# A change to a kernel

A Trainium2 kernel in Tile. Each change is traced through the code before it is run; then its result is given, and at the end why.

## The inputs

From the reference program:

~~~python
kernel_name = 'mk_flamingo_gated_d1_seqx_r4_399f49'
~~~

The reference program's inputs, by name, type and shape:

~~~text
x: float32 [8, 512, 256]
ctx_768: float32 [8, 1024, 192]
mask_BxS_bf1: bool [8, 512]
mask_BxS2_bf1: bool [8, 1024]
g_xattn: float32 [1]
g_ffn: float32 [1]
L0_xattn_Wq: float32 [256, 128]
L0_xattn_Wk: float32 [192, 128]
L0_xattn_Wv: float32 [192, 256]
L0_xattn_W_film_in: float32 [256, 512]
L0_xattn_b_film_in: float32 [512]
L0_xattn_W_film_out: float32 [256, 512]
L0_xattn_b_film_out: float32 [512]
L0_xattn_g_norm_in: float32 [256]
L0_xattn_b_norm_in: float32 [256]
L0_xattn_g_norm_out: float32 [256]
L0_xattn_b_norm_out: float32 [256]
L0_xattn_g_ffn: float32 [256]
L0_xattn_b_ffn: float32 [256]
L0_xattn_W1: float32 [256, 1024]
L0_xattn_b1: float32 [1024]
L0_xattn_W2: float32 [1024, 256]
L0_xattn_b2: float32 [256]
L0_xattn_log_dt: float32 [256]
L0_xattn_A_re: float32 [256, 64]
L0_xattn_A_im: float32 [256, 64]
L0_xattn_C_re: float32 [256, 64]
L0_xattn_C_im: float32 [256, 64]
L0_xattn_D_skip: float32 [256]
L0_xattn_mod_gate: float32 []
L0_ffn_gate_w: float32 [256, 8]
L0_ffn_sh_gate: float32 [256, 512]
L0_ffn_sh_up: float32 [256, 512]
L0_ffn_sh_down: float32 [512, 256]
L0_ffn_rt_gate: float32 [8, 256, 512]
L0_ffn_rt_up: float32 [8, 256, 512]
L0_ffn_rt_down: float32 [8, 512, 256]
~~~

## The kernel

This version passes the check below. Parts that the changes do not touch are left out, as marked.

~~~python
import math
from functools import partial
from contextlib import ExitStack
import numpy as np
import concourse.bass as bass
import concourse.tile as tile
from concourse import mybir
from concourse.masks import make_identity
from concourse._compat import with_exitstack
F32 = mybir.dt.float32
BF16 = mybir.dt.bfloat16
U8 = mybir.dt.uint8
U32 = mybir.dt.uint32
I32 = mybir.dt.int32
AF = mybir.ActivationFunctionType
ALU = mybir.AluOpType
AX = mybir.AxisListType
PSUM = bass.MemoryType.PSUM
P = 128
EPS = 1e-5
NEG = -1e30
TAKEN = -3e38
EPS32 = 2.0 ** -23
MAGIC = 12582912.0
PI_IN = 3.1415925
C1 = 6.28125
C2 = 2.0 * math.pi - C1
NA, NCC = 16, 32
DC = 32
HOP = {"PE": 0.28, "DVE": 0.15, "ACT": 0.22, "POOL": 0.18, "SP": 0.1, "DMA": 0.1}
TABLES = {"Exp": "e", "Tanh": "e", "Gelu": "g", "Silu": "s", "Sin": "t"}
class Op:
    __slots__ = ("i", "eng", "fn", "cost", "lat", "table", "acc", "succ", "npred", "est", "tiles", "end", "start", "what", "k")
class Plan:
    def __init__(self, nc):
        self.nc = nc
        self.ops = []
        self.noting = False
        self.lead = 0
        self.seen = {}
        self.tiles = {}
        self.queues = {}
    def engine(self, name, real):
        plan = self
        class Proxy:
            def __getattr__(self, method):
                f = getattr(real, method)
                def call(*args, **kw):
                    if not plan.noting:
                        return f(*args, **kw)
                    plan.note(name, method, partial(f, *args, **kw), args, kw)
                return call
        return Proxy()
# ... lines 54 to 64 left out
        row = 1
        for n in list(t.shape)[1:]:
            row *= n
        p0, lo = divmod(ap.offset, row)
# ... lines 69 to 104 left out
    def note_dma(self, eng, fn, out, ins, whole=False):
        if not self.noting:
            return fn()
        op = Op()
        op.eng, op.fn, op.table, op.cost = eng, fn, None, 0.9
        op.what = ("dma", out.tensor.name if hasattr(out, "tensor") else out.name)
        op.lat = 2.9 + self.width(out) * P * 4 / WIRE
        self.add(op, ins, [out], whole)
# ... lines 113 to 147 left out
    def width(v):
        n = 1
        for k in list(v.shape)[1:]:
            n *= k
        return n
    def add(self, op, ins, outs, whole=False):
# ... lines 154 to 157 left out
        for writes, aps in ((False, ins), (True, outs)):
            for ap in aps:
# ... lines 160 to 174 left out
                else:
                    rs.append((p0, p1, lo, hi, op.i))
                meta = getattr(t, "tag_meta", None)
                if meta is not None:
# ... lines 179 to 190 left out
    def order(self):
# ... lines 192 to 194 left out
        wire = 0.0
        left = {t: len(v[1]) for t, v in self.tiles.items()}
        last = {t: 0.0 for t in self.tiles}
        slots = {}
# ... lines 199 to 203 left out
        def offer(op):
            op.npred -= 1
            if op.npred == 0:
                avail[op.eng].append(op)
        for op in ops:
            op.npred += 1 + len(op.tiles)
        def grant(q):
            s = slots[id(q)]
            while s and q[2] < len(q[1]):
                t = q[1][q[2]]
                q[2] += 1
                at = min(s)
                s.remove(at)
                for i in self.tiles[t][1]:
                    ops[i].est = max(ops[i].est, at)
                    offer(ops[i])
# ... lines 220 to 224 left out
        while len(done) < total:
# ... lines 226 to 263 left out
            for t in o.tiles:
                left[t] -= 1
                last[t] = max(last[t], fin)
                if left[t] == 0:
                    q = self.tiles[t][0]
                    slots[id(q)].append(last[t] + 0.15)
# ... lines 270 to 273 left out
    def ahead(self, gen, lead):
        while True:
            self.lead = lead
            end = next(gen, StopIteration) is StopIteration
            self.lead = 0
            if end:
                return
            yield
    def issue(self, tc):
        self.noting = False
        ET = mybir.EngineType
        with tc.manual_schedule(engines={ET.PE, ET.DVE, ET.Activation, ET.Pool, ET.SP}):
            for o in self.order():
                o.fn()
SLOW = 1.1
SWITCH = 100
WIRE = 350e3
NPREP = 13
LEAD_A, LEAD_P = 0, 0
BETWEEN = 3
def bc(ap, axis, n):
    ap = ap.unsqueeze(axis)
    shape = list(ap.shape)
    shape[axis] = n
    return ap.broadcast_to(shape)
@with_exitstack
def tile_kernel(ctx: ExitStack, tc: tile.TileContext, a: dict, out: bass.AP):
    nc = tc.nc
    x, cx = a["x"], a["ctx_768"]
    B, T, D = x.shape
    G, DV = cx.shape[1:]
    H, DH = 4, 32
    KTOP = 32
    HID = a["L0_xattn_W1"].shape[1]
    NST = a["L0_xattn_A_re"].shape[1]
    NE, _, NI = a["L0_ffn_rt_gate"].shape
    NT, NG, DK = T // P, G // P, DV // 2
    ND, NH, NIC, NF = D // P, HID // P, NI // P, T // P
    L = T // 2
    NL, NFFT = L // P, 2 * L
    SCALE = 1.0 / float(np.sqrt(np.float32(DH)))
    CAP = B * T + P
    DX = D + 1
    NBLK = B * T // P + NE - 1
    FIRST = 1
    TAKE = {b: NF for b in range(FIRST + 1, B - 1)}
    TAKE[FIRST] = NF * (FIRST + 1) - 5
    TAKE[B - 1] = NBLK - 1 - sum(TAKE.values())
    const = ctx.enter_context(tc.tile_pool(name="const", bufs=1))
    wpool = ctx.enter_context(tc.tile_pool(name="wpool", bufs=5))
    pa = ctx.enter_context(tc.tile_pool(name="pa", bufs=1))
    pk = ctx.enter_context(tc.tile_pool(name="pk", bufs=2))
    pq = ctx.enter_context(tc.tile_pool(name="pq", bufs=4))
    pr = ctx.enter_context(tc.tile_pool(name="pr", bufs=1))
    dr = ctx.enter_context(tc.tile_pool(name="dr", bufs=1, space=bass.MemoryType.DRAM))
    ps_sc = ctx.enter_context(tc.tile_pool(name="ps_sc", bufs=1, space=PSUM))
    ps_ac = ctx.enter_context(tc.tile_pool(name="ps_ac", bufs=1, space=PSUM))
    ps_mm = ctx.enter_context(tc.tile_pool(name="ps_mm", bufs=4, space=PSUM))
    ctx.enter_context(nc.allow_non_contiguous_dma(reason="small vectors"))
    plan = Plan(nc)
    V, S, GP, TE, SY = (plan.engine(n, e) for n, e in (
# ... lines 335 to 337 left out
    def bank(name):
        return ps_mm.tile([P, 512], F32, tag="mm", name=name)
    ident = const.tile([P, P], F32, name="ident")
    make_identity(nc, ident)
    ones = const.tile([P, P], F32, name="ones")
    V.memset(ones, 1.0)
    ones16 = const.tile([P, P], BF16, name="ones16")
    V.memset(ones16, 1.0)
    before16 = const.tile([P, P], BF16, name="before16")
    V.memset(before16, 1.0)
    GP.affine_select(before16, before16, pattern=[[1, P]], compare_op=ALU.is_gt, fill=0.0,
                     base=0, channel_multiplier=-1)
    plan.noting = True
    mhalf = const.tile([P, NT], F32, name="mhalf")
    V.memset(mhalf, -0.5)
    alt = const.tile([P, 1], F32, name="alt")
    junk = const.tile([P, G], BF16, name="junk")
    junk2 = const.tile([P, D], BF16, name="junk2")
    def load_x(b, pool, tag):
        t = pool.tile([P, NT, D], F32, tag=tag, name=f"{tag}{b}")
        SY.dma_start(t, x[b].rearrange("(c p) d -> p c d", p=P))
        return t
    def prepare(b, s):
        s.xt = load_x(b, pk, "xt")
        s.cx = pk.tile([P, NG, DV], F32, tag="cx", name=f"cx{b}")
        halves = 2 if b == 0 else 1
        for i in range(halves):
            cs = slice(i * NG // halves, (i + 1) * NG // halves)
            (nc.sync if b else nc.scalar).dma_start(
                s.cx[:, cs], cx[b].rearrange("(c p) d -> p c d", p=P)[:, cs])
        yield
        mu = pk.tile([P, NT], F32, tag="mu", name=f"mu{b}")
        va = pk.tile([P, 3, NT], F32, tag="va", name=f"va{b}")
# ... lines 371 to 382 left out
        GP.tensor_tensor(s.rs2, s.rs2, mhalf, ALU.pow)
        yield
        s.kT = pk.tile([P, G], F32, tag="kT", name=f"kT{b}")
        for q in range(G // 512):
            cT = pa.tile([DK, 2, 512], F32, tag="cT", name=f"cT{b}_{q}")
            for k in range(2):
                p_ = bank(f"pc{b}_{k}_{q}")
                for i in range(4):
                    TE.transpose(p_[:DK, i * P : (i + 1) * P],
                                 s.cx[:, q * 4 + i, k * DK : (k + 1) * DK], ident)
                S.copy(cT[:, k, :], p_[:DK])
            yield
            p_ = bank(f"pk{b}_{q}")
            for k in range(2):
                TE.matmul(p_, wk[:, k, :], cT[:, k, :], start=(k == 0), stop=(k == 1))
            S.copy(s.kT[:, q * 512 : (q + 1) * 512], p_)
        yield
        for t in range(NT):
            S.activation(s.xt[:, t, :], s.xt[:, t, :], AF.Copy, scale=rs[:, t : t + 1])
        xT = pa.tile([P, ND, T], F32, tag="cT", name=f"xT{b}")
        for c in range(ND):
            p_ = bank(f"px{b}_{c}")
            for t in range(NT):
                TE.transpose(p_[:, t * P : (t + 1) * P], s.xt[:, t, c * P : (c + 1) * P], ident)
            S.copy(xT[:, c, :], p_)
        yield
        s.qT = pk.tile([P, T], F32, tag="qT", name=f"qT{b}")
        p_ = bank(f"pq{b}")
        for c in range(ND):
            TE.matmul(p_, wq[:, c, :], xT[:, c, :], start=(c == 0), stop=(c == ND - 1))
        S.copy(s.qT, p_)
        yield
    def masks(b, s):
        vm = pk.tile([P, G], U8, tag="e", name=f"vm{b}")
        S.dma_start(vm, a["mask_BxS2_bf1"][b : b + 1, :].broadcast_to([P, G]))
        s.mb = pk.tile([P, G], BF16, tag="sg", name=f"mb{b}")
        V.tensor_scalar(s.mb, vm, -NEG, NEG, ALU.mult, ALU.add)
        nv = pk.tile([P, 2], F32, tag="mu", name=f"nv{b}")
        V.tensor_reduce(nv[:, 0:1], vm, AX.X, ALU.max)
        V.reciprocal(nv[:, 1:2], nv[:, 0:1])
        s.tw = pk.tile([P, NT], F32, tag="lnrs", name=f"tw{b}")
        V.tensor_mul(nv[:, 0:1], nv[:, 0:1], nv[:, 1:2])
        V.tensor_scalar(s.tw, tmask[:, b * NT : (b + 1) * NT], nv[:, 0:1], None, ALU.mult)
    states = [St() for _ in range(B)]
    for b, s_ in enumerate(states):
        s_.prep = plan.ahead(prepare(b, s_), LEAD_P)
    next(states[0].prep)
    wq = const.tile([P, ND, P], F32, name="wq")
    SY.dma_start(wq, a["L0_xattn_Wq"].rearrange("(c p) n -> p c n", p=P))
    wk = const.tile([DK, 2, P], F32, name="wk")
    SY.dma_start(wk, a["L0_xattn_Wk"].rearrange("(c p) n -> p c n", p=DK))
    tmask = const.tile([P, B * NT], F32, name="tmask")
    mk = const.tile([P, B * (G + T) // P], U8, name="mk")
    cnt = const.tile([P, B * NT * H], F32, name="cnt")
    ftab = const.tile([P, 3, NL, L], F32, name="ftab")
    wf = const.tile([DK + 1, 2, 4 * D], F32, name="wf")
    b2r = const.tile([P, D], BF16, name="b2r")
    gate = const.tile([P, ND, NE], F32, name="gate")
    gout = const.tile([P, D], F32, name="gout")
    bout = const.tile([P, D], F32, name="bout")
    gff = const.tile([P, ND], F32, name="gff")
    bff = const.tile([P, ND], F32, name="bff")
    b1 = const.tile([P, NH], F32, name="b1")
    scal = const.tile([P, 3], F32, name="scal")
    iota8 = const.tile([P, NE], F32, name="iota8")
    iotab = const.tile([P, NBLK], F32, name="iotab")
    iotap = const.tile([P, NBLK], F32, name="iotap")
    capse = const.tile([P, NE], F32, name="capse")
    blim = const.tile([P, 2, NBLK], F32, name="blim")
    tid = const.tile([P, B * NT], I32, name="tid")
    xtab = dr.tile([NE * CAP + P, DX], F32, name="xtab")
    cum = const.tile([P, NT + 1, NE], BF16, name="cum")
    pdone = const.tile([P, NE], F32, name="pdone")
    pre = const.tile([P, 4, 2 * NE], F32, name="pre")
    base = const.tile([P, NE + 1], F32, name="base")
    blk = {b: const.tile([P, 2, n], I32, name=f"blk{b}") for b, n in TAKE.items()}
    few = const.tile([P, 1], F32, name="few")
    free = const.tile([P, NE], I32, name="free")
    for t_ in (cum, pdone, pre):
        GP.memset(t_, 0.0)
    GP.memset(base, float(1 << 20))
    GP.memset(blim[:, 0], float(NE - 1))
    GP.memset(blim[:, 1], float(NE * CAP))
    kf = [const.tile([P, NL, 3, D], F32, name=f"kf{i}") for i in range(2)]
    def row(v, n):
        return v.rearrange("(o d) -> o d", o=1).broadcast_to([n, v.shape[0]])
    def ln_stats(src, name):
        st = pk.tile([P, NT, 6], F32, tag="lnst", name=f"st_{name}")
        mv = pk.tile([P, NT, 2], F32, tag="lnmv", name=f"mv_{name}")
        rs = pk.tile([P, NT], F32, tag="lnrs", name=f"rs_{name}")
        ms = pk.tile([P, NT], F32, tag="lnms", name=f"ms_{name}")
# ... lines 474 to 481 left out
    def normalise(dst, src, rs, ms):
        for t in range(NT):
            S.activation(dst[:, t, :], src[:, t, :], AF.Identity, bias=ms[:, t : t + 1],
                         scale=rs[:, t : t + 1])
    def transposed(src, tag, name, g=None, b=None):
        t_ = pr.tile([P, ND, T], F32, tag=tag, name=name)
        for c in range(ND):
            p_ = bank(f"{name}_p{c}")
            for t in range(NT):
                TE.transpose(p_[:, t * P : (t + 1) * P], src[:, t, c * P : (c + 1) * P], ident)
            if g is None:
                S.copy(t_[:, c, :], p_)
            else:
                S.activation(t_[:, c, :], p_, AF.Identity, bias=b[:, c : c + 1], scale=g[:, c : c + 1])
        return t_
    def spectrum(src, f, r, name):
        p_ = bank(name)
        blocks = src.rearrange("p (b c) d -> p c b d", b=2)
        for c in range(NL):
            TE.matmul(p_, ftab[:, r, c, f * P : (f + 1) * P], blocks[:, c],
                      start=(c == 0), stop=(c == NL - 1))
        return p_.rearrange("p (b d) -> p b d", b=2)
    def setup():
        q = SY
        us = pr.tile([P, 8, D], F32, tag="yf", name="us")
        raws = pr.tile([P, 4, D], F32, tag="xe", name="raws")
        ats = pr.tile([P, 4, D], F32, tag="hT", name="ats")
        dds = pr.tile([P, 4, D], F32, tag="xr", name="dds")
        q.dma_start(alt, a["alt"].rearrange("(p o) -> p o", o=1))
        ld = us[:, 6, :]
        q.dma_start(ld, row(a["L0_xattn_log_dt"], P))
        for i, n in enumerate(("A_re", "A_im", "C_re", "C_im")):
            r = raws[:, i, :].rearrange("p (c h n) -> p c h n", c=ND, h=2)
            for h in range(2):
                q.dma_start(r[:, :, h, :], a["L0_xattn_" + n].rearrange("(c p) n -> p c n", p=P))
        q.dma_start(scal[:, 0:1], row(a["L0_xattn_mod_gate"], P))
        q.dma_start(scal[:, 1:2], row(a["g_xattn"], P))
        q.dma_start(scal[:, 2:3], row(a["g_ffn"], P))
        wv = pk.tile([DK, 2, D], F32, tag="ga", name="wv")
        q.dma_start(wv, a["L0_xattn_Wv"].rearrange("(c p) n -> p c n", p=DK))
        film_w = [wtile(n, a["L0_xattn_W_" + n]) for n in ("film_in", "film_out")]
        q.dma_start(wf[DK : DK + 1, 0, : 2 * D], row(a["L0_xattn_b_film_in"], 1))
        q.dma_start(wf[DK : DK + 1, 0, 2 * D :], row(a["L0_xattn_b_film_out"], 1))
        b2 = pk.tile([1, D], F32, tag="mn", name="b2")
        q.dma_start(b2, row(a["L0_xattn_b2"], 1))
        gin = pk.tile([DK + 1, 2, D], F32, tag="sg", name="gin")
        q.dma_start(gin[:, 0], row(a["L0_xattn_g_norm_in"], DK + 1))
        q.dma_start(gin[:, 1], row(a["L0_xattn_b_norm_in"], DK + 1))
        ft = a["ftab"].rearrange("(c p two) r f -> p two r c f", p=P, two=2)
        for i, r in enumerate((0, 1, 1)):
            SY.dma_start(ftab[:, i], ft[:, 0, r, :NL, :L])
        altc = a["alt"].rearrange("(p o) -> p o", o=1)
        altr = a["alt"].rearrange("(o p) -> o p", o=1)
        for c in range(NL):
            SY.dma_start(ftab[:, 1, c, 0:1], altc)
            SY.dma_start(ftab[0:1, 2, 0, c * P : (c + 1) * P], altr)
        q.dma_start(gout, row(a["L0_xattn_g_norm_out"], P))
        q.dma_start(bout, row(a["L0_xattn_b_norm_out"], P))
        q.dma_start(gff, a["L0_xattn_g_ffn"].rearrange("(c p) -> p c", p=P))
        q.dma_start(bff, a["L0_xattn_b_ffn"].rearrange("(c p) -> p c", p=P))
        q.dma_start(b1, a["L0_xattn_b1"].rearrange("(c p) -> p c", p=P))
        q.dma_start(gate, a["L0_ffn_gate_w"].rearrange("(c p) e -> p c e", p=P))
        dskip = const.tile([1, D], F32, name="dskip")
        q.dma_start(dskip, row(a["L0_xattn_D_skip"], 1))
        for m, k, n in ((a["mask_BxS2_bf1"], 0, B * G // P), (a["mask_BxS_bf1"], B * G // P, B * T // P)):
            q.dma_start(mk[:, k : k + n], m.rearrange("b (q g) -> (b q) g", g=n))
        zrow = pk.tile([P, DX], F32, tag="xb", name="zrow")
        GP.memset(zrow, 0.0)
        GP.memset(zrow[:, D : D + 1].bitcast(I32), 1 << 20)
        q.dma_start(xtab[NE * CAP :, :], zrow)
        yield
        io = const.tile([P, NBLK], I32, name="io")
        GP.iota(io, pattern=[[1, NBLK]], base=0, channel_multiplier=0)
        ioc = const.tile([P, NBLK], F32, name="ioc")
        GP.tensor_copy(ioc, io)
        ioa = const.tile([P, NA], F32, name="ioa")
        GP.tensor_scalar(ioa, ioc[:, :NA], float(NCC), None, ALU.mult)
        GP.tensor_copy(iota8, ioc[:, :NE])
        GP.tensor_scalar(iotap, ioc, float(P), None, ALU.mult)
        GP.tensor_scalar(capse, iota8, float(CAP), None, ALU.mult)
        GP.tensor_copy(iotab, ioc)
        GP.iota(tid, pattern=[[P, B * NT]], base=0, channel_multiplier=1)
        S.activation(scal[:, 1:3], scal[:, 1:3], AF.Tanh)
        p_ = bank("p_wv")
        for c in range(ND):
            for k in range(2):
                TE.transpose(p_[:, c * DV + k * DK : c * DV + (k + 1) * DK],
                             wv[:, k, c * P : (c + 1) * P], ident[:DK, :DK])
        wvT = pk.tile([P, ND, DV], F32, tag="t2", name="wvT")
        S.copy(wvT.rearrange("p c v -> p (c v)"), p_[:, : ND * DV])
        for i, w in enumerate(film_w):
            for k in range(2):
                p_ = bank(f"p_wf{i}_{k}")
                for c in range(ND):
                    TE.matmul(p_[:DK], wvT[:, c, k * DK : (k + 1) * DK], w[:, c, :],
                              start=(c == 0), stop=(c == ND - 1))
                V.tensor_scalar(wf[:DK, k, i * 2 * D : (i + 1) * 2 * D], p_[:DK],
                                scal[:DK, 0:1], 1.0 / H, ALU.mult, ALU.mult)
            r_ = wf[DK : DK + 1, 0, i * 2 * D : (i + 1) * 2 * D]
            g_ = scal[DK : DK + 1, 0:1]
            V.tensor_scalar(r_[:, :D], r_[:, :D], g_, 1.0, ALU.mult, ALU.add)
            V.tensor_scalar(r_[:, D:], r_[:, D:], g_, None, ALU.mult)
        for k, n in enumerate((DK + 1, DK)):
            sc_, sh_ = wf[:n, k, :D], wf[:n, k, D : 2 * D]
            t_ = pk.tile([DK + 1, D], F32, tag="ga", name=f"gb{k}")
            GP.tensor_mul(t_[:n], sc_, gin[:n, 1])
            GP.tensor_add(sh_, sh_, t_[:n])
            GP.tensor_mul(sc_, sc_, gin[:n, 0])
        GP.memset(b2r, 0.0)
        b3 = pk.tile([1, 3, D], BF16, tag="sg", name="b3")
        for i in range(3):
            GP.tensor_copy(b3[:, i, :], b2)
            GP.tensor_sub(b2, b2, b3[:, i, :])
        q.dma_start(b2r[0:3, :], b3)
        for t_ in (gout, bout):
            GP.tensor_scalar(t_, t_, scal[:, 1:2], None, ALU.mult)
        yield
        kx, rx, px, dt = (us[:, i, :] for i in range(4))
        V.tensor_scalar(kx, ld, 1.0 / math.log(2.0), MAGIC, ALU.mult, ALU.add)
        V.tensor_scalar(kx, kx, MAGIC, None, ALU.subtract)
        V.tensor_scalar(kx, kx, -126.0, 127.0, ALU.max, ALU.min)
        V.scalar_tensor_tensor(rx, kx, -0.693359375, ld, ALU.mult, ALU.add)
        V.scalar_tensor_tensor(rx, kx, 2.12194440e-4, rx, ALU.mult, ALU.add)
        V.tensor_scalar(px, rx, 1.0 / 5040, None, ALU.mult)
        for k in (720, 120, 24, 6, 2, 1):
            V.scalar_tensor_tensor(px, px, 1.0 / k, rx, ALU.add, ALU.mult)
        two = us[:, 4, :]
        V.tensor_scalar(two.bitcast(I32), kx, 127.0, 8388608.0, ALU.add, ALU.mult)
        V.scalar_tensor_tensor(dt, px, 1.0, two, ALU.add, ALU.mult)
        yield
        at = {}
        for i, n in enumerate(("A_re", "A_im", "C_re", "C_im")):
            p_ = bank("p_" + n)
            for c in range(ND):
                TE.transpose(p_[:, c * P : (c + 1) * P],
                             raws[:, i, c * P : (c + 1) * P], ident)
            t_ = ats[:, i, :]
            S.copy(t_, p_[:, :D])
            at[n] = t_
        ar, ai, cr, ci = (at[n] for n in ("A_re", "A_im", "C_re", "C_im"))
        dr, di, uu, vv = (dds[:, i, :] for i in range(4))
        V.tensor_mul(dr, ar, dt)
        V.tensor_mul(di, ai, dt)
        def reduced(r, th, k):
            V.tensor_scalar(k, th, 1.0 / (2.0 * math.pi), MAGIC, ALU.mult, ALU.add)
            V.tensor_scalar(k, k, MAGIC, None, ALU.subtract)
            V.scalar_tensor_tensor(r, k, -C1, th, ALU.mult, ALU.add)
            V.scalar_tensor_tensor(r, k, -C2, r, ALU.mult, ALU.add)
            V.tensor_scalar(r, r, PI_IN, -PI_IN, ALU.min, ALU.max)
        def small(tag):
            return us[:, int(tag[1]), :]
        th, e1, w0 = small("u0"), small("u1"), small("u2")
        S.activation(th, dr, AF.Tanh, scale=0.5)
        V.tensor_scalar(w0, th, -1.0, 1.0, ALU.mult, ALU.add)
        V.reciprocal(w0, w0)
# ... lines 637 to 640 left out
        S.activation(hs, rd, AF.Sin, scale=0.5)
# ... lines 642 to 666 left out
        V.tensor_mul(dci, dci, a2)
        lo, hi = slice(0, NST), slice(NST, 2 * NST)
        tn = us[:, 2, :]
        V.tensor_scalar(tn, di, 1.0 / (2.0 * math.pi), None, ALU.mult)
        hpi = const.tile([P, 1], F32, name="hpi")
        V.memset(hpi, math.pi / 2)
        V.tensor_scalar(uu[lo], dcr[lo], 2.0, None, ALU.mult)
        V.tensor_scalar(uu[hi], dci[hi], -2.0, None, ALU.mult)
        V.tensor_scalar(vv[lo], dci[lo], -2.0, None, ALU.mult)
        V.tensor_scalar(vv[hi], dcr[hi], -2.0, None, ALU.mult)
        yield
        ktime = pr.tile([P, NF, D], F32, tag="xm", name="ktime")
        for s in range(D // DC):
            ds = slice(s * DC, (s + 1) * DC)
            def big(pool, tag, n, name):
                return pool.tile([P, DC * n], F32, tag=tag, name=f"{name}{s}").rearrange(
                    "p (d n) -> p d n", n=n)
            ta, tk, tp = big(pk, "ga", NA, "ta"), big(pk, "sg", NA, "tk"), big(pk, "t2", NA, "tp")
            GP.tensor_mul(ta, bc(tn[:, ds], 2, NA), bc(ioa, 1, DC))
            GP.tensor_mul(tp, bc(dr[:, ds], 2, NA), bc(ioa, 1, DC))
# ... lines 687 to 700 left out
            V.tensor_sub(qa, qa, qk)
            S.activation(qk[lo], qa[lo], AF.Abs)
            S.activation(qk[lo], qk[lo], AF.Sin, bias=hpi[lo], scale=-2.0 * PI_IN)
            S.activation(qk[hi], qa[hi], AF.Sin, scale=2.0 * PI_IN)
            S.activation(qq, qq, AF.Exp)
            V.tensor_mul(qq, qq, qk)
            pz = bank(f"pz{s}")
            for d in range(DC):
                TE.matmul(pz[:NCC, d * NA : (d + 1) * NA], qq[:, d, :], tp[:, d, :],
                          start=True, stop=True)
            z = pz[:NCC].rearrange("p (d t j) -> p j t d", t=NF, j=NA // NF)
            for j in range(NA // NF):
                S.copy(ktime[j * NCC : (j + 1) * NCC, :, ds], z[:, j])
            yield
        V.tensor_add(ktime[0:1, 0, :], ktime[0:1, 0, :], dskip)
        cf = const.tile([P, NL], F32, name="cf")
        V.memset(cf, 2.0 / NFFT)
        V.memset(cf[0:1, 0:1], 1.0 / NFFT)
        for f in range(NL):
            for r in range(2):
                p3 = spectrum(ktime, f, r, f"pf{f}_{r}")
# ... lines 722 to 724 left out
                V.tensor_scalar(k1, p3[:, 1], c_, None, ALU.mult)
                V.scalar_tensor_tensor(k1, k0, alt, k1, ALU.mult, ALU.add)
            for k in kf:
                V.tensor_copy(k[:, f, 2, :], k[:, f, 0, :])
        for k in kf:
            V.tensor_copy(k[0:1, 0, 2, :], k[0:1, 0, 1, :])
            V.memset(k[0:1, 0, 1, :], 0.0)
        yield
    def weighted(b, s, t, acc):
        aT = pa.tile([P, NG, P], F32, tag="aT", name=f"aT{b}_{t}")
        for q in range(NG // 4):
            p_ = bank(f"pa{b}_{t}_{q}")
            for i in range(4):
                g = 4 * q + i
                TE.transpose(p_[:, i * P : (i + 1) * P], acc[:, g * P : (g + 1) * P], ident)
            S.copy(aT[:, 4 * q : 4 * q + 4, :].rearrange("p g t -> p (g t)"), p_)
        p_ = bank(f"pu{b}_{t}")
        for k in range(2):
            for g in range(NG):
                TE.matmul(p_[:DK, k * P : (k + 1) * P], s.cx[:, g, k * DK : (k + 1) * DK],
                          aT[:, g, :], start=(g == 0), stop=(g == NG - 1))
        S.copy(s.uT[:DK, :, t * P : (t + 1) * P],
               p_[:DK, : 2 * P].rearrange("p (k t) -> p k t", k=2))
    def scores(b, s, t, h0):
        n = f"{b}_{t}_{h0}"
        sc = [pq.tile([P, G], F32, tag="s", name=f"sc{n}_{i}") for i in range(2)]
        for q in range(G // 512):
            qs = slice(q * 512, (q + 1) * 512)
            pS = []
            for i in range(2):
                hp = slice((h0 + i) * DH, (h0 + i + 1) * DH)
                pS.append(ps_sc.tile([P, 512], F32, tag="sc", name=f"pS{n}_{i}_{q}", bufs=2))
                TE.matmul(pS[i], s.qT[hp, t * P : (t + 1) * P], s.kT[hp, qs], start=True, stop=True)
            for i in range(2):
                S.copy(sc[i][:, qs], pS[i])
        return sc
    def attention(states):
# ... lines 762 to 764 left out
        for k, (b, t, h0) in enumerate(steps):
            s, sc = states[b], ahead
            if k + 1 < len(steps):
                b_, t_, h_ = steps[k + 1]
                for _ in states[b_].prep:
                    pass
                ahead = scores(b_, states[b_], t_, h_)
            if (t, h0) == (0, 0):
                s.uT = pk.tile([DK + 1, 2, T], F32, tag="uT", name=f"uT{b}")
                GP.memset(s.uT[DK : DK + 1, 0, :], 1.0)
            if h0 == 0:
                acc = pk.tile([P, G], F32, tag="acc", name=f"acc{b}_{t}")
            n = f"{b}_{t}_{h0}"
            top = pk.tile([P, 2, KTOP + 8], F32, tag="top", name="top" + n)
            sm = pk.tile([P, 5, 2], F32, tag="sm", name="sm" + n)
            nm, nb, na, su, ri = (sm[:, k_, :] for k_ in range(5))
            e_, mn = [], []
            for i in range(2):
                m_ = pk.tile([P, 2, G // 2], F32, tag="mn", name=f"mn{n}_{i}")
                mn.append(m_)
                lo, hi = sc[i][:, : G // 2], sc[i][:, G // 2 :]
                V.tensor_tensor(m_[:, 0], lo, hi, ALU.max)
                mi = m_.bitcast(I32)
                GP.tensor_tensor(mi[:, 1], lo.bitcast(I32), hi.bitcast(I32), ALU.add)
                GP.tensor_tensor(mi[:, 1], mi[:, 1], mi[:, 0], ALU.subtract)
            for i in range(2):
                for r in range(KTOP // 8):
                    t8 = top[:, i, r * 8 : r * 8 + 8]
                    src = mn[i][:, 0] if r == 0 else left
                    V.max(t8, src)
                    if r == 0:
                        S.activation(nm[:, i : i + 1], t8[:, 0:1], AF.Copy, scale=-SCALE)
                        left = pk.tile([P, G // 2], F32, tag="left", name=f"left{n}_{i}")
                    if r < KTOP // 8 - 1:
                        V.match_replace(left, t8, src, TAKEN)
                e_.append(pk.tile([P, G], F32, tag="e", name=f"e{n}_{i}"))
                S.activation(e_[i], sc[i], AF.Exp, bias=nm[:, i : i + 1], scale=SCALE)
                if i == 0:
                    yield
                    if behind is not None:
                        behind()
                        behind = None
            for i in range(2):
                V.max(top[:, i, KTOP:], mn[i][:, 1])
            t8 = pk.tile([P, 2, 8], F32, tag="t8", name="t8" + n)
            for i in range(2):
# ... lines 811 to 826 left out
            if h0 + 2 == H:
                behind = partial(weighted, b, s, t, acc)
            yield
        behind()
    def attention_masked(b, s):
        s.uT = pk.tile([DK + 1, 2, T], F32, tag="uT", name=f"uT{b}")
        GP.memset(s.uT[DK : DK + 1, 0, :], 1.0)
        for t in range(NT):
            acc = pk.tile([P, G], F32, tag="acc", name=f"acc{b}_{t}")
            for h in range(H):
# ... lines 837 to 839 left out
                sc = pq.tile([P, G], F32, tag="s", name="sc" + n)
                for q in range(G // 512):
                    qs = slice(q * 512, (q + 1) * 512)
                    pS = ps_sc.tile([P, 512], F32, tag="sc", name=f"pS{n}_{q}", bufs=2)
                    TE.matmul(pS, s.qT[hp, t * P : (t + 1) * P], s.kT[hp, qs],
                              start=True, stop=False)
                    TE.matmul(pS, ones16[h1, :], s.mb[h1, qs], start=False, stop=True)
                    S.copy(sc[:, qs], pS)
                wk_ = pk.tile([P, G], F32, tag="e", name="wk" + n)
                top = pk.tile([P, KTOP], F32, tag="top", name="top" + n)
                sm = pk.tile([P, 4], F32, tag="sm", name="sm" + n)
# ... lines 851 to 867 left out
    def film(i, s, t, name):
        p_ = bank(name)
        for k, n in enumerate((DK + 1, DK)):
            TE.matmul(p_, s.uT[:n, k, t * P : (t + 1) * P], wf[:n, k, i * 2 * D : (i + 1) * 2 * D],
                      start=(k == 0), stop=(k == 1))
        return p_
    def wtile(name, ap, pool=wpool, tag="w"):
        t_ = pool.tile([P, 1024], F32, tag=tag, name=name)
        k = ap.shape[0] // P
        t3 = t_.rearrange("p (c n) -> p c n", c=k)
        SY.dma_start(t3, ap.rearrange("(c p) n -> p c n", p=P))
        return t3
    def shared(b):
        return [wtile(f"sh_{n}{b}", a["L0_ffn_sh_" + n]) for n in ("gate", "up", "down")]
    def add_to(acc, i, n, lhs, rhs):
        for t in range(NT):
            TE.matmul(acc[:, t, :], lhs(t), rhs, start=(i == 0 and t % 2 == 0),
                      stop=(i == n - 1), skip_group_check=True)
    def cols(ga, t):
        return ga[:, t * P : (t + 1) * P]
    def mixed(b, s):
        xm = pr.tile([P, NT, D], F32, tag="xm", name=f"xm{b}")
        for t in range(NT):
# ... lines 891 to 893 left out
            V.tensor_add(xm[:, t, :], xm[:, t, :], p_[:, D:])
            yield
        yf = pr.tile([P, NL, 2, 2, D], F32, tag="yf", name=f"yf{b}")
        for f in range(NL):
            re, im = (spectrum(xm, f, r, f"pxf{b}_{f}_{r}") for r in range(2))
            y = yf[:, f]
            t2 = pk.tile([P, 2, 2, D], F32, tag="t2", name=f"t2_{b}_{f}")
            t3 = pk.tile([P, 2, 2, D], F32, tag="t3", name=f"t3_{b}_{f}", bufs=1)
            V.tensor_mul(y, bc(re, 1, 2), bc(kf[0][:, f, 0:2], 2, 2))
            V.tensor_mul(t3[:, 0], bc(re[:, 0], 1, 2), kf[1][:, f, 0:2])
            V.tensor_mul(t2, bc(im, 1, 2), bc(kf[0][:, f, 1:3], 2, 2))
            V.tensor_mul(t3[:, 1], bc(im[:, 0], 1, 2), kf[1][:, f, 1:3])
            GP.tensor_add(y[:, :, 1], y[:, :, 1], t3[:, 0])
            GP.tensor_sub(y[:, 0], y[:, 0], t2[:, 0])
            GP.tensor_add(y[:, 1], y[:, 1], t2[:, 1])
            GP.tensor_sub(y[:, 0, 1], y[:, 0, 1], t3[:, 1, 0])
            GP.tensor_add(y[:, 1, 1], y[:, 1, 1], t3[:, 1, 1])
            yield
        xr = s.xr = pr.tile([P, NT, D], F32, tag="xr", name=f"xr{b}")
        for c in range(NL):
            p_ = bank(f"py{b}_{c}")
            steps = [(f, r) for f in range(NL) for r in range(2)]
            for i, (f, r) in enumerate(steps):
                TE.matmul(p_, ftab[:, 2 * r, f, c * P : (c + 1) * P], yf[:, f, r].rearrange("p b d -> p (b d)"),
                          start=(i == 0), stop=(i == len(steps) - 1))
            S.copy(xr.rearrange("p (b c) d -> p c b d", b=2)[:, c], p_.rearrange("p (b d) -> p b d", b=2))
            for t in (c, NL + c):
                p_ = film(1, s, t, f"pfo{b}_{t}")
                V.tensor_mul(xr[:, t, :], xr[:, t, :], p_[:, :D])
                V.tensor_add(xr[:, t, :], xr[:, t, :], p_[:, D:])
                GP.tensor_add(xr[:, t, :], xr[:, t, :], s.xt[:, t, :])
            yield
    def after_mix(b, s, between=()):
        xr = s.xr
        w1 = [wtile(f"w1_{b}_{c}", a["L0_xattn_W1"][c * P : (c + 1) * P, :]) for c in range(ND)]
        w2 = [wtile(f"w2_{b}_{c}", a["L0_xattn_W2"][c * 512 : (c + 1) * 512, :]) for c in range(NH // 4)]
        xo = load_x(b, pa, "xo")
        clear = cleared() if b == B - 1 else None
        rs, ms = ln_stats(xr, f"c{b}")
        hh = pr.tile([P, NT, D], F32, tag="xm", name=f"hh{b}")
        normalise(hh, xr, rs, ms)
        hT = transposed(hh, "hT", f"hT{b}", gff, bff)
        acc = ps_ac.tile([P, NT, D], F32, tag="ac", name=f"am{b}")
        for k in range(NH):
            p_ = bank(f"pm{b}_{k}")
            for c in range(ND):
                TE.matmul(p_, w1[c][:, 0, k * P : (k + 1) * P], hT[:, c, :],
                          start=(c == 0), stop=(c == ND - 1))
            ga = pk.tile([P, T], F32, tag="ga", name=f"ga{b}_{k}")
            S.activation(ga, p_, AF.Gelu, bias=b1[:, k : k + 1])
            add_to(acc, k, NH + 1, lambda t: ga[:, t * P : (t + 1) * P], w2[k // 4][:, k % 4, :])
            if clear is not None:
                clear(k)
            if k % 2:
                yield
        add_to(acc, NH, NH + 1, lambda t: ones16, b2r)
        for _ in between:
            yield
        ew = shared(b)
        V.tensor_add(xr, xr, acc)
        rs, ms = ln_stats(xr, f"d{b}")
        normalise(xr, xr, rs, ms)
        for t in range(NT):
            GP.tensor_mul(xr[:, t, :], xr[:, t, :], gout)
            GP.tensor_add(xo[:, t, :], xo[:, t, :], bout)
            GP.tensor_add(xr[:, t, :], xr[:, t, :], xo[:, t, :])
        yield
        rs, ms = ln_stats(xr, f"e{b}")
        hx = pr.tile([P, NT, DX], F32, tag="xm", name=f"hd{b}")
# ... lines 963 to 965 left out
        hdT = transposed(hd, "hT", f"hdT{b}")
        pg = bank(f"pg{b}")
        for t in range(NT):
            for c in range(ND):
                TE.matmul(pg[:, t * NE : (t + 1) * NE], hdT[:, c, t * P : (t + 1) * P], gate[:, c, :],
                          start=(c == 0), stop=(c == ND - 1))
        lg = pk.tile([P, NT, NE], F32, tag="lg", name=f"lg{b}", bufs=1)
        V.tensor_copy(lg, pg[:, : NT * NE].rearrange("p (t e) -> p t e", e=NE))
        mx = pk.tile([P, NT, 8], F32, tag="mx", name=f"mx{b}", bufs=1)
        ix = pk.tile([P, NT, 8], U32, tag="ix", name=f"ix{b}", bufs=1)
# ... lines 976 to 978 left out
        fx = pk.tile([P, NT], F32, tag="fx", name=f"fx{b}", bufs=1)
        V.tensor_copy(fx, ix[:, :, 0])
        sg_ = pk.tile([P, NT], F32, tag="sg_", name=f"sgm{b}", bufs=1)
# ... lines 982 to 984 left out
        oh = pk.tile([P, NT, NE], BF16, tag="oh", name=f"oh{b}", bufs=1)
        cu = cum
        V.tensor_tensor(oh, bc(iota8, 1, NT), bc(fx, 2, NE), ALU.is_equal)
        for t in range(NT):
            V.tensor_add(cu[:, t + 1, :], cu[:, t, :], oh[:, t, :])
        pw = bank(f"pw{b}")
        oh2 = oh.rearrange("p t e -> p (t e)")
        TE.matmul(pw[:, : NT * NE], before16, oh2, start=True, stop=False)
        TE.matmul(pw[:, : NT * NE], ones16, cu[:, :NT, :].rearrange("p t e -> p (t e)"),
                  start=False, stop=True)
        rk = pk.tile([P, NT, NE], F32, tag="rk", name=f"rk{b}", bufs=1)
        V.tensor_mul(rk, pw[:, : NT * NE].rearrange("p (t e) -> p t e", e=NE), oh)
        rn = pk.tile([P, 2, NT], F32, tag="rn", name=f"rn{b}", bufs=1)
        V.tensor_reduce(rn[:, 0], rk, AX.X, ALU.add)
        V.scalar_tensor_tensor(rn[:, 1], fx, float(CAP), rn[:, 0], ALU.mult, ALU.add)
        ix_ = pk.tile([P, NT], I32, tag="ix_", name=f"row{b}")
# ... lines 1001 to 1007 left out
        if b in TAKE and not general:
            blocks_of(blk[b], TAKE[b], b == B - 1)
        yield
        acc = ps_ac.tile([P, NT, D], F32, tag="ac", name=f"ae{b}")
        wg, wu, wd = ew
        late = None
        for i in range(NIC):
            isl = slice(i * P, (i + 1) * P)
            p1, p2 = bank(f"p1_{b}_{i}"), bank(f"p2_{b}_{i}")
            for p_, w in ((p1, wg), (p2, wu)):
                for c in range(ND):
                    TE.matmul(p_, w[:, c, isl], hdT[:, c, :], start=(c == 0), stop=(c == ND - 1))
            sg = pk.tile([P, T], F32, tag="sg", name=f"sg{b}_{i}")
            S.activation(sg, p1, AF.Silu)
            ga = pk.tile([P, T], F32, tag="ga", name=f"ge{b}_{i}")
            V.tensor_mul(ga, sg, p2)
            if late is not None:
                late()
            late = partial(add_to, acc, i, NIC, partial(cols, ga), wd[:, i, :])
            if i % 2:
                yield
        late()
        V.scalar_tensor_tensor(xr, acc, scal[:, 2:3], xr, ALU.mult, ALU.add)
        SY.dma_start(out[b].rearrange("(c p) d -> p c d", p=P), xr)
        yield
    def blocks_of(to, n, all_):
        pc = bank(f"pcnt_{to.name}")
        TE.matmul(pc[:, :NE], ones16, cum[:, NT, :], start=True, stop=True)
        w_ = pk.tile([P, 3, NE], F32, tag="bw", name=f"bw_{to.name}", bufs=1)
# ... lines 1037 to 1051 left out
        cm = pk.tile([P, 2, n, NE], F32, tag="t2", name=f"cm_{to.name}")
        V.tensor_tensor(cm[:, 0], bc(iotab[:, :n], 2, NE), bc(en, 1, n), ALU.is_ge)
        V.tensor_mul(cm[:, 1], cm[:, 0], bc(di, 1, n))
        rd = pk.tile([P, 2, n], F32, tag="rd", name=f"rd_{to.name}", bufs=1)
# ... lines 1056 to 1058 left out
    def cleared():
# ... lines 1060 to 1063 left out
        zt = pk.tile([P, n, DX], F32, tag="cx", name="zt")
        GP.memset(zt, 0.0)
        GP.memset(zt[:, :, D:].bitcast(I32), 1 << 20)
        def put(e):
            r = nc.sync.value_load(free[0:1, e : e + 1], min_val=e * CAP, max_val=e * CAP + B * T - T)
            nc.sync.dma_start(xtab[bass.ds(r, n * P), :].rearrange("(p n) d -> p n d", n=n), zt)
        def clear(e):
            plan.note_dma("SP", partial(put, e), xtab[: n * P, :].rearrange("(p n) d -> p n d", n=n),
                          [zt, free], True)
        return clear
    orows = out.rearrange("b t d -> (b t) d")
    def rows_of(bl, i, n, tag="xb"):
        xb = pk.tile([P, DX], F32, tag=tag, name=f"xb{n}")
        def load():
            r = nc.sync.value_load(bl[0:1, 1, i : i + 1], min_val=0, max_val=NE * CAP)
            nc.sync.dma_start(xb, xtab[bass.ds(r, P), :])
        plan.note_dma("SP", load, xb, [bl, xtab])
        return xb
    def block(bl, i, n, xb=None):
        if xb is None:
            xb = rows_of(bl, i, n)
        def load_w(w, m):
            e = nc.sync.value_load(bl[0:1, 0, i : i + 1], min_val=0, max_val=NE - 1)
            ap = a["L0_ffn_rt_" + m][bass.ds(e, 1)].rearrange("o k n -> (o k) n")
            nc.sync.dma_start(w, ap.rearrange("(c p) n -> p c n", p=P))
        room = ((pq, "s"), (pk, "e"), (pk, "acc")) if attended else ((wpool, "w"),) * 3
        ws = []
        for m, k, (pool, tag) in zip(("gate", "up", "down"), (ND, ND, NIC), room):
            t_ = pool.tile([P, 1024], F32, tag=tag, name=f"rt_{m}{n}")
# ... lines 1093 to 1095 left out
        to = pk.tile([P, 1], I32, tag="to", name=f"to{n}", bufs=3)
        GP.tensor_copy(to, xb[:, D : D + 1].bitcast(I32))
        p_ = bank(f"pxb{n}")
        for c in range(ND):
            TE.transpose(p_[:, c * P : (c + 1) * P], xb[:, c * P : (c + 1) * P], ident)
        xT = pk.tile([P, ND, P], F32, tag="xbT", name=f"xbT{n}")
        S.copy(xT.rearrange("p c t -> p (c t)"), p_[:, : ND * P])
        p1, p2 = bank(f"pg{n}"), bank(f"pu{n}")
        for p_, w in ((p1, wg), (p2, wu)):
# ... lines 1105 to 1108 left out
        sg = pk.tile([P, T], F32, tag="sg", name=f"sgr{n}")
        S.activation(sg, p1, AF.Silu)
        ga = pk.tile([P, T], F32, tag="ga", name=f"ger{n}")
        V.tensor_mul(ga, sg, p2)
        def down():
            py = (ps_sc.tile([P, 512], F32, tag="sc", name=f"pyr{n}", bufs=2) if attended
                  else bank(f"pyr{n}"))
            for k in range(NIC):
                TE.matmul(py[:, :D], ga[:, k * P : (k + 1) * P], wd[:, k, :],
                          start=(k == 0), stop=(k == NIC - 1))
            yb = pk.tile([P, D], F32, tag="yb", name=f"yb{n}")
            S.activation(yb, py[:, :D], AF.Copy, scale=scal[:, 2:3])
            GP.indirect_dma_start(out=orows, out_offset=bass.IndirectOffsetOnAxis(ap=to, axis=0),
                                  in_=yb, in_offset=None, bounds_check=B * T - 1, oob_is_err=False,
                                  compute_op=ALU.add)
        return down
    def routed(b, i0, i1, rows=None):
        late = None
        for i in range(i0, i1):
            now = block(blk[b], i, f"{b}_{i}", rows and rows[i])
            if late is not None:
                late()
            late = now
            if i + 1 == i1:
                late()
            yield
    def beside(*parts):
        live = [[g, n, 0] for g, n in parts]
        while live:
            one = min(live, key=lambda x: x[2] / x[1])
            if next(one[0], StopIteration) is StopIteration:
                live.remove(one)
            one[2] += 1
            yield
    def together(*parts):
        for _ in beside(*parts):
            pass
    def chain(gens):
        for g in gens:
            yield from g
    def some(g, n):
        for _ in range(n):
            if next(g, StopIteration) is StopIteration:
                return
            yield
    n_att, n_mix, n_mlp, n_set, n_prep = NT * H, 8, 10, 6 + D // DC, NPREP
    attended = general = False
    for _ in states[0].prep:
# ... lines 1157 to 1177 left out
    for _ in att:
# ... lines 1179 to 1183 left out
    ok = const.tile([P, 4], F32, name="ok")
# ... lines 1185 to 1189 left out
    p_ = bank("p_ok")
    TE.matmul(p_[0:1, 0:1], ok[:, 2:3], ones[:, 0:1], start=True, stop=True)
    oki = const.tile([1, 1], I32, name="oki")
    V.tensor_copy(oki, p_[0:1, 0:1])
    rows_ok = nc.values_load(oki[0:1, 0:1], min_val=0, max_val=P)
    with tc.If(rows_ok < P):
        tm8 = pk.tile([B * NT, P], U8, tag="xb", name="tm8")
        SY.dma_start(tm8, a["mask_BxS_bf1"].rearrange("b (c p) -> (b c) p", p=P))
        tmf = pk.tile([B * NT, P], F32, tag="xbT", name="tmf")
# ... lines 1199 to 1202 left out
        for t_ in (cum, pdone):
# ... lines 1204 to 1212 left out
        blks = const.tile([P, 2, NBLK], I32, name="blks")
# ... lines 1214 to 1217 left out
_INS = [
# ... lines 1219 to 1224 left out
def _tables(t):
    k = np.outer(np.arange(t), np.arange(t)) % (2 * t)
    w = k * (np.pi / t)
    alt = np.where(np.arange(P) % 2, -1.0, 1.0)
    return {"ftab": np.stack([np.cos(w), -np.sin(w)], 1).astype(np.float32), "alt": alt.astype(np.float32)}
def kernel(**inputs):
# ... lines 1231 to 1241 left out
    for n, v in given.items():
        arrays[f"in_{n}_dram"] = v
        args[n] = nc.dram_tensor(f"in_{n}_dram", v.shape, mybir.dt.from_np(v.dtype), kind="ExternalInput").ap()
    o = nc.dram_tensor("out_0_dram", shape, F32, kind="ExternalOutput").ap()
# ... lines 1246 to 1250 left out
~~~

## The check

Each version is built for the chip and then run in the instruction-level simulator with its race detector on. The run must end, and the outputs must be finite and agree with the reference within bounds. A version can fail by a data race, a semaphore race, a deadlock, NaN or inf, wrong values, a read of memory that it has not written, or a refusal by the build. The simulator fills memory that was never written with NaN and refuses most reads of bytes that still belong to an earlier tile. Tile gives a tile its slot at its first write; tiles of one tag take their slots in the order in which the code first writes them, while other ready work may be reordered; a deadlock over slots is found when the kernel is built.

## Change 1, to the kernel above

~~~diff
--- before.py
+++ after.py
@@ -514,37 +514,6 @@
             r = raws[:, i, :].rearrange("p (c h n) -> p c h n", c=ND, h=2)
             for h in range(2):
                 q.dma_start(r[:, :, h, :], a["L0_xattn_" + n].rearrange("(c p) n -> p c n", p=P))
-        q.dma_start(scal[:, 0:1], row(a["L0_xattn_mod_gate"], P))
-        q.dma_start(scal[:, 1:2], row(a["g_xattn"], P))
-        q.dma_start(scal[:, 2:3], row(a["g_ffn"], P))
-        wv = pk.tile([DK, 2, D], F32, tag="ga", name="wv")
-        q.dma_start(wv, a["L0_xattn_Wv"].rearrange("(c p) n -> p c n", p=DK))
-        film_w = [wtile(n, a["L0_xattn_W_" + n]) for n in ("film_in", "film_out")]
-        q.dma_start(wf[DK : DK + 1, 0, : 2 * D], row(a["L0_xattn_b_film_in"], 1))
-        q.dma_start(wf[DK : DK + 1, 0, 2 * D :], row(a["L0_xattn_b_film_out"], 1))
-        b2 = pk.tile([1, D], F32, tag="mn", name="b2")
-        q.dma_start(b2, row(a["L0_xattn_b2"], 1))
-        gin = pk.tile([DK + 1, 2, D], F32, tag="sg", name="gin")
-        q.dma_start(gin[:, 0], row(a["L0_xattn_g_norm_in"], DK + 1))
-        q.dma_start(gin[:, 1], row(a["L0_xattn_b_norm_in"], DK + 1))
-        ft = a["ftab"].rearrange("(c p two) r f -> p two r c f", p=P, two=2)
-        for i, r in enumerate((0, 1, 1)):
-            SY.dma_start(ftab[:, i], ft[:, 0, r, :NL, :L])
-        altc = a["alt"].rearrange("(p o) -> p o", o=1)
-        altr = a["alt"].rearrange("(o p) -> o p", o=1)
-        for c in range(NL):
-            SY.dma_start(ftab[:, 1, c, 0:1], altc)
-            SY.dma_start(ftab[0:1, 2, 0, c * P : (c + 1) * P], altr)
-        q.dma_start(gout, row(a["L0_xattn_g_norm_out"], P))
-        q.dma_start(bout, row(a["L0_xattn_b_norm_out"], P))
-        q.dma_start(gff, a["L0_xattn_g_ffn"].rearrange("(c p) -> p c", p=P))
-        q.dma_start(bff, a["L0_xattn_b_ffn"].rearrange("(c p) -> p c", p=P))
-        q.dma_start(b1, a["L0_xattn_b1"].rearrange("(c p) -> p c", p=P))
-        q.dma_start(gate, a["L0_ffn_gate_w"].rearrange("(c p) e -> p c e", p=P))
-        dskip = const.tile([1, D], F32, name="dskip")
-        q.dma_start(dskip, row(a["L0_xattn_D_skip"], 1))
-        for m, k, n in ((a["mask_BxS2_bf1"], 0, B * G // P), (a["mask_BxS_bf1"], B * G // P, B * T // P)):
-            q.dma_start(mk[:, k : k + n], m.rearrange("b (q g) -> (b q) g", g=n))
         zrow = pk.tile([P, DX], F32, tag="xb", name="zrow")
         GP.memset(zrow, 0.0)
         GP.memset(zrow[:, D : D + 1].bitcast(I32), 1 << 20)
@@ -561,41 +530,6 @@
         GP.tensor_scalar(capse, iota8, float(CAP), None, ALU.mult)
         GP.tensor_copy(iotab, ioc)
         GP.iota(tid, pattern=[[P, B * NT]], base=0, channel_multiplier=1)
-        S.activation(scal[:, 1:3], scal[:, 1:3], AF.Tanh)
-        p_ = bank("p_wv")
-        for c in range(ND):
-            for k in range(2):
-                TE.transpose(p_[:, c * DV + k * DK : c * DV + (k + 1) * DK],
-                             wv[:, k, c * P : (c + 1) * P], ident[:DK, :DK])
-        wvT = pk.tile([P, ND, DV], F32, tag="t2", name="wvT")
-        S.copy(wvT.rearrange("p c v -> p (c v)"), p_[:, : ND * DV])
-        for i, w in enumerate(film_w):
-            for k in range(2):
-                p_ = bank(f"p_wf{i}_{k}")
-                for c in range(ND):
-                    TE.matmul(p_[:DK], wvT[:, c, k * DK : (k + 1) * DK], w[:, c, :],
-                              start=(c == 0), stop=(c == ND - 1))
-                V.tensor_scalar(wf[:DK, k, i * 2 * D : (i + 1) * 2 * D], p_[:DK],
-                                scal[:DK, 0:1], 1.0 / H, ALU.mult, ALU.mult)
-            r_ = wf[DK : DK + 1, 0, i * 2 * D : (i + 1) * 2 * D]
-            g_ = scal[DK : DK + 1, 0:1]
-            V.tensor_scalar(r_[:, :D], r_[:, :D], g_, 1.0, ALU.mult, ALU.add)
-            V.tensor_scalar(r_[:, D:], r_[:, D:], g_, None, ALU.mult)
-        for k, n in enumerate((DK + 1, DK)):
-            sc_, sh_ = wf[:n, k, :D], wf[:n, k, D : 2 * D]
-            t_ = pk.tile([DK + 1, D], F32, tag="ga", name=f"gb{k}")
-            GP.tensor_mul(t_[:n], sc_, gin[:n, 1])
-            GP.tensor_add(sh_, sh_, t_[:n])
-            GP.tensor_mul(sc_, sc_, gin[:n, 0])
-        GP.memset(b2r, 0.0)
-        b3 = pk.tile([1, 3, D], BF16, tag="sg", name="b3")
-        for i in range(3):
-            GP.tensor_copy(b3[:, i, :], b2)
-            GP.tensor_sub(b2, b2, b3[:, i, :])
-        q.dma_start(b2r[0:3, :], b3)
-        for t_ in (gout, bout):
-            GP.tensor_scalar(t_, t_, scal[:, 1:2], None, ALU.mult)
-        yield
         kx, rx, px, dt = (us[:, i, :] for i in range(4))
         V.tensor_scalar(kx, ld, 1.0 / math.log(2.0), MAGIC, ALU.mult, ALU.add)
         V.tensor_scalar(kx, kx, MAGIC, None, ALU.subtract)
@@ -712,6 +646,77 @@
             for j in range(NA // NF):
                 S.copy(ktime[j * NCC : (j + 1) * NCC, :, ds], z[:, j])
             yield
+        q.dma_start(scal[:, 0:1], row(a["L0_xattn_mod_gate"], P))
+        q.dma_start(scal[:, 1:2], row(a["g_xattn"], P))
+        q.dma_start(scal[:, 2:3], row(a["g_ffn"], P))
+        wv = pk.tile([DK, 2, D], F32, tag="ga", name="wv")
+        q.dma_start(wv, a["L0_xattn_Wv"].rearrange("(c p) n -> p c n", p=DK))
+        film_w = [wtile(n, a["L0_xattn_W_" + n]) for n in ("film_in", "film_out")]
+        q.dma_start(wf[DK : DK + 1, 0, : 2 * D], row(a["L0_xattn_b_film_in"], 1))
+        q.dma_start(wf[DK : DK + 1, 0, 2 * D :], row(a["L0_xattn_b_film_out"], 1))
+        b2 = pk.tile([1, D], F32, tag="mn", name="b2")
+        q.dma_start(b2, row(a["L0_xattn_b2"], 1))
+        gin = pk.tile([DK + 1, 2, D], F32, tag="sg", name="gin")
+        q.dma_start(gin[:, 0], row(a["L0_xattn_g_norm_in"], DK + 1))
+        q.dma_start(gin[:, 1], row(a["L0_xattn_b_norm_in"], DK + 1))
+        q.dma_start(gate, a["L0_ffn_gate_w"].rearrange("(c p) e -> p c e", p=P))
+        for m, k, n in ((a["mask_BxS2_bf1"], 0, B * G // P), (a["mask_BxS_bf1"], B * G // P, B * T // P)):
+            q.dma_start(mk[:, k : k + n], m.rearrange("b (q g) -> (b q) g", g=n))
+        S.activation(scal[:, 1:3], scal[:, 1:3], AF.Tanh)
+        p_ = bank("p_wv")
+        for c in range(ND):
+            for k in range(2):
+                TE.transpose(p_[:, c * DV + k * DK : c * DV + (k + 1) * DK],
+                             wv[:, k, c * P : (c + 1) * P], ident[:DK, :DK])
+        wvT = pk.tile([P, ND, DV], F32, tag="t2", name="wvT")
+        S.copy(wvT.rearrange("p c v -> p (c v)"), p_[:, : ND * DV])
+        for i, w in enumerate(film_w):
+            for k in range(2):
+                p_ = bank(f"p_wf{i}_{k}")
+                for c in range(ND):
+                    TE.matmul(p_[:DK], wvT[:, c, k * DK : (k + 1) * DK], w[:, c, :],
+                              start=(c == 0), stop=(c == ND - 1))
+                V.tensor_scalar(wf[:DK, k, i * 2 * D : (i + 1) * 2 * D], p_[:DK],
+                                scal[:DK, 0:1], 1.0 / H, ALU.mult, ALU.mult)
+            r_ = wf[DK : DK + 1, 0, i * 2 * D : (i + 1) * 2 * D]
+            g_ = scal[DK : DK + 1, 0:1]
+            V.tensor_scalar(r_[:, :D], r_[:, :D], g_, 1.0, ALU.mult, ALU.add)
+            V.tensor_scalar(r_[:, D:], r_[:, D:], g_, None, ALU.mult)
+        for k, n in enumerate((DK + 1, DK)):
+            sc_, sh_ = wf[:n, k, :D], wf[:n, k, D : 2 * D]
+            t_ = pk.tile([DK + 1, D], F32, tag="ga", name=f"gb{k}")
+            GP.tensor_mul(t_[:n], sc_, gin[:n, 1])
+            GP.tensor_add(sh_, sh_, t_[:n])
+            GP.tensor_mul(sc_, sc_, gin[:n, 0])
+        GP.memset(b2r, 0.0)
+        b3 = pk.tile([1, 3, D], BF16, tag="sg", name="b3")
+        for i in range(3):
+            GP.tensor_copy(b3[:, i, :], b2)
+            GP.tensor_sub(b2, b2, b3[:, i, :])
+        q.dma_start(b2r[0:3, :], b3)
+        for t_ in (gout, bout):
+            GP.tensor_scalar(t_, t_, scal[:, 1:2], None, ALU.mult)
+        vt = pk.tile([2 * ND + NH, P], F32, tag="left", name="vt")
+        for i, (n, v) in enumerate((("b1", NH), ("g_ffn", ND), ("b_ffn", ND))):
+            lo = (0, NH, NH + ND)[i]
+            q.dma_start(vt[lo : lo + v, :], a["L0_xattn_" + n].rearrange("(c p) -> c p", p=P))
+        p_ = bank("p_vec")
+        TE.transpose(p_[:, : 2 * ND + NH], vt, ident[: 2 * ND + NH, : 2 * ND + NH])
+        for v, lo, n in ((b1, 0, NH), (gff, NH, ND), (bff, NH + ND, ND)):
+            V.tensor_copy(v, p_[:, lo : lo + n])
+        yield
+        dskip = const.tile([1, D], F32, name="dskip")
+        q.dma_start(dskip, row(a["L0_xattn_D_skip"], 1))
+        ft = a["ftab"].rearrange("(c p two) r f -> p two r c f", p=P, two=2)
+        for i, r in enumerate((0, 1, 1)):
+            SY.dma_start(ftab[:, i], ft[:, 0, r, :NL, :L])
+        altc = a["alt"].rearrange("(p o) -> p o", o=1)
+        altr = a["alt"].rearrange("(o p) -> o p", o=1)
+        for c in range(NL):
+            SY.dma_start(ftab[:, 1, c, 0:1], altc)
+            SY.dma_start(ftab[0:1, 2, 0, c * P : (c + 1) * P], altr)
+        q.dma_start(gout, row(a["L0_xattn_g_norm_out"], P))
+        q.dma_start(bout, row(a["L0_xattn_b_norm_out"], P))
         V.tensor_add(ktime[0:1, 0, :], ktime[0:1, 0, :], dskip)
         cf = const.tile([P, NL], F32, name="cf")
         V.memset(cf, 2.0 / NFFT)
~~~

### Trace

1. Hunks in order.
 - Hunk 1 removes from the head of `setup` the loads of `scal`, `wv` (tag "ga"), `film_w` (wpool "w"), the bias row of `wf`, `b2` ("mn"), `gin` ("sg"), `ftab`, `gout`, `bout`, `gff`, `bff`, `b1`, `gate`, `dskip` and `mk`.
 - Hunk 2 removes the Tanh, the `wvT` and `wf` folding, `b2r`, the scaling of `gout`/`bout`, and one `yield`.
 - Hunk 3 puts these after the `ktime` loop. It adds a `vt` tile ("left"), a bank `p_vec` and three copies. The loads of `dskip`, `ftab`, `gout` and `bout` stand after a new `yield`, below the folding.

2. Do the early parts of `setup` still have their inputs? `ld = us[:, 6, :]`, `raws` and `alt` are still loaded at the head. The steps from `kx` through `ktime` read `ld`, `raws`, `tn`, `dr`, `ioa` and `hpi`. In the printed lines none of them reads `scal`, `wf`, `gin` or `ftab`. `ioa` comes from the iota part, which remains. This closes for the visible code; lines 637 to 666 and 687 to 700 are left out.

3. Is `scal` written before its readers? The three `q.dma_start(scal[:, ...])` lines come first in the moved block, then `S.activation(scal[:, 1:3], ..., AF.Tanh)`, then `g_ = scal[DK : DK + 1, 0:1]`. Each write is noted before its read, so the dependency exists.

4. Is the `wf` chain intact? The bias rows are loaded into partition 32, and the matmuls fill partitions 0..31. `wvT` is copied from `p_wv` before `p_wf` is formed. `gin` is loaded before `GP.tensor_mul(t_[:n], sc_, gin[:n, 1])`. The order inside the block is the old one.

5. Do the slots close into a cycle? Tag "ga" has 2 buffers and takes `wv`, `gb0`, `gb1` after the `ta` tiles. `wv` is last read by the transposes into `p_wv`, before `gb1` needs its slot. Tag "sg" takes `gin`, then `b3`; neither needs the other's slot back. "mn" takes one `b2`, and "left" takes one `vt` with a last read at its transpose. No held tile awaits a later tile that needs its slot in these lines.

6. Is the new `vt` path legal? `vt` has `2 * ND + NH` rows. With D = 256 (`p_[:, D:]` on a 512-wide bank of 2*D) ND is 2. With HID = 1024 (`w1` tiles of 1024 columns holding one row block) NH is 8, giving 12 rows. The loads cover rows 0..7, 8..9 and 10..11, all 12. The transpose uses `ident[:12, :12]` and writes `p_[:, :12]` in fp32, 48 bytes of one bank. VectorE reads PSUM and writes SBUF. Columns 0..7 go to `b1`, 8..9 to `gff`, 10..11 to `bff`, matching the `lo` values.

7. Are `dskip` and `ftab` written before use? `q.dma_start(dskip, ...)` precedes `V.tensor_add(ktime[0:1, 0, :], ..., dskip)`, and `ftab` is loaded before `spectrum(ktime, ...)`. `altc` and `altr` overwrite parts of `ftab` after its main load, as before. These hold.

8. Who writes `gout` and `bout` before `GP.tensor_scalar(t_, t_, scal[:, 1:2], None, ALU.mult)`? Both are `const.tile([P, D], F32)` in a pool with bufs=1. No memset names them: the GP.memset loop covers `cum, pdone, pre`, and the lines right after it `base` and `blim`. The only loads are `q.dma_start(gout, row(a["L0_xattn_g_norm_out"], P))` and its `bout` twin. Those lines now stand below the scaling, after the `yield` and the `ftab` loads.

9. Could the planner place the loads earlier? The scaling is noted first, as a writer of `gout`; the load is a later writer of the same bytes. The overlap orders the load after the scaling. So on every order consistent with the noted one, GpSimd reads 128 × 256 fp32 elements of `gout` that nothing wrote, holding the NaN fill.

10. What follows if the read were let through? The load replaces the NaN with raw norm weights that no longer carry `tanh(g_xattn)`. `GP.tensor_mul(xr[:, t, :], xr[:, t, :], gout)` then applies an unscaled gain, so the values would differ from the reference as well.

11. Weighing: the unwritten read of `gout` is certain and comes before the wrong gain can reach an output. The same event could be reported as NaN on the way. The forecast is a read of never-written memory, with wrong values behind it; the other moves hold as printed.

Verdict before the run: it reads memory that it has not written, or goes out of bounds (chance of passing: 3 in 100).

### Result

The version read memory that it had not written, or went out of bounds.

~~~text
RuntimeError: Attempt to read data for sbuf tensor gout_113 (id: 25) accessed memory that's uninitialized
~~~

## Trying a fix

Step 8 already found this fault: the message's `gout_113` (id: 25) is the `gout` tile that the scaling by `scal[:, 1:2]` reads unwritten. A repair must supply both loads before that loop; `bout` has the same slip and is mended with it.

~~~diff
--- before.py
+++ after.py
@@ -695,4 +695,6 @@
             GP.tensor_sub(b2, b2, b3[:, i, :])
         q.dma_start(b2r[0:3, :], b3)
+        q.dma_start(gout, row(a["L0_xattn_g_norm_out"], P))
+        q.dma_start(bout, row(a["L0_xattn_b_norm_out"], P))
         for t_ in (gout, bout):
             GP.tensor_scalar(t_, t_, scal[:, 1:2], None, ALU.mult)
@@ -716,6 +718,4 @@
             SY.dma_start(ftab[:, 1, c, 0:1], altc)
             SY.dma_start(ftab[0:1, 2, 0, c * P : (c + 1) * P], altr)
-        q.dma_start(gout, row(a["L0_xattn_g_norm_out"], P))
-        q.dma_start(bout, row(a["L0_xattn_b_norm_out"], P))
         V.tensor_add(ktime[0:1, 0, :], ktime[0:1, 0, :], dskip)
         cf = const.tile([P, NL], F32, name="cf")
~~~

Both tiles are now loaded in full before they are scaled, and no later load overwrites the scaled values. The patch adds no tile, and the loads stay in the moved block. The remaining risk is a fault that the first one hid, such as a reader in the left-out lines that runs before the moved block. The printed lines show no such reader, so a pass is likely. Chance of passing: 86 in 100.

The patched version passed the check.

The run confirms that the patched version passes in the simulator; it was not run on a chip. The patch cures the fault: the scaling reads loaded weights and nothing overwrites its result. It adds no wait beyond what the data needs. It gives up only the later place of the `gout` and `bout` loads; the `ftab` and `dskip` loads stay after the `yield`. The two loads were not tested apart.

## Why change 1 failed

The rule that decides the case: an update in place is a read first, so the load that feeds it must stand before it in code order. A load that stands after it becomes a later writer, ordered behind the update. This follows from how the plan notes each access in turn. Before the change both loads stood at the head of `setup`, ahead of the scaling, and that order protected it.

By the code a chip would be harmed too (not run): the scaling would work on leftover bytes, and the load would then put unscaled weights in their place.

The trace in hindsight. The forecast was right. Step 8 decided it, asking who writes `gout` before the scaling and finding the loads below. Step 9's count, 128 by D = 256, agrees with the shape. Step 6's "12 rows" rests on HID = 1024, inferred from `w1` tiles of 1024 columns; its ranges 0..7, 8..9 and 10..11 follow. The patched version keeps the `vt` lines and passes, which settles that doubt and the slot doubt of step 5 for this check. Step 2 rested partly on left-out lines. Step 4's partition 32 and partitions 0..31 assume DK = 32, but DK is `DV // 2` and DV is 192, the last size of `ctx_768`, so they are partition 96 and partitions 0..95; the order it argues does not depend on the number. The unscaled gain of step 10 was not observed by itself, since the run stopped at the read.

To carry over. When loads or uses are moved, with or without a `yield` between them, check for each tile updated in place, such as `gout`, that its load still stands before that first update in code order.
